# Second phase (out projection, layer norm, prototype-routed FFN): batch loops unrolled in Python, per-batch order of the engines rearranged, last batch pipelined by token half

A Trainium2 kernel in raw Bass, reviewed for correctness before it was run.

## The reference

~~~python
import numpy as np
import jax
import jax.numpy as jnp
def _softmax(x, axis=-1):
    return jax.nn.softmax(x, axis=axis)
def _gelu(x):
    return jax.nn.gelu(x, approximate=True)
def _silu(x):
    return jax.nn.silu(x)
def _sigmoid(x):
    return jax.nn.sigmoid(x)
def _layernorm(x, axis=-1, eps=1e-05):
    m = jnp.mean(x, axis=axis, keepdims=True)
    v = jnp.var(x, axis=axis, keepdims=True)
    return (x - m) / jnp.sqrt(v + eps)
def _scatter_add(tgt, idx, src, axis=0):
    return tgt.at[idx].add(src)
def _segment_sum(src, seg, n):
    return jax.ops.segment_sum(src, seg, n)
kernel_name = 'mk_xattn_ffn_d1_seqx_r2_00abdd'
def setup_inputs(seed: int=0):
    np.random.seed(seed)
    _w = jnp.asarray
    def _rec_inputs():
        import jax
        import jax.numpy as jnp
        _rk = jax.random.key(seed)
        x = -0.0002928 + 1 * jax.random.normal(jax.random.fold_in(_rk, 1), (8, 224, 512), jnp.float32)
        _lenS = 224 - jax.random.randint(jax.random.fold_in(_rk, 7), (8,), 0, max(1, 224 // 4) + 1, jnp.int32)
        _lenS2 = 750 - jax.random.randint(jax.random.fold_in(_rk, 8), (8,), 0, max(1, 750 // 4) + 1, jnp.int32)
        _ctx_1024P = jax.random.normal(jax.random.fold_in(_rk, 11), (8, 16, 512), jnp.float32)
        _ctx_1024c = jax.random.dirichlet(jax.random.fold_in(_rk, 511), 0.3 * jnp.ones((16,), jnp.float32), (8, 750))
        _ctx_1024t = jnp.einsum('bsk,bkd->bsd', _ctx_1024c, _ctx_1024P)
        _ctx_1024t = _ctx_1024t * jax.lax.rsqrt(jnp.mean(jnp.square(_ctx_1024t)) + 1e-12) * 0.953939
        ctx_1024 = -1.39393e-06 + 0.999914 * (_ctx_1024t + 0.3 * jax.random.normal(jax.random.fold_in(_rk, 611), (8, 750, 512), jnp.float32))
        fside_1xSxS2_0 = 0.000675642 + 1.00031 * jax.random.normal(jax.random.fold_in(_rk, 12), (1, 224, 750), jnp.float32)
        _validS = jnp.arange(224)[None, :] < _lenS[:, None]
        _validS2 = jnp.arange(750)[None, :] < _lenS2[:, None]
        _causal = jnp.tril(jnp.ones((224, 224), dtype=bool))
        mask_BxS2_bk0 = jnp.logical_not(jnp.broadcast_to(_validS2[:, :], (8, 750)))
        return (x, ctx_1024, fside_1xSxS2_0, mask_BxS2_bk0)
    x, ctx_1024, fside_1xSxS2_0, mask_BxS2_bk0 = _rec_inputs()
    def _L0_xattn_setup():
        import jax, jax.numpy as jnp
        import numpy as np
        EMBED_DIM = 512
        NUM_HEADS = 16
        HEAD_DIM = EMBED_DIM // NUM_HEADS
        SCALING = float(HEAD_DIM * 1.0) ** (-0.5)
        NEG_INF = float(np.finfo(np.float32).min)
        key = jax.random.key(seed)
        ks = jax.random.split(key, 8)
        B, T, S, E = (2, 1024, 1024, EMBED_DIM)
        return {'query': jax.random.normal(ks[0], (B, T, E), jnp.float32), 'key': jax.random.normal(ks[1], (B, S, E), jnp.float32), 'value': jax.random.normal(ks[2], (B, S, E), jnp.float32), 'attn_bias': jax.random.normal(ks[3], (1, T, S), jnp.float32), 'key_padding_mask': jax.random.randint(ks[4], (B, S), 0, 2).astype(bool), 'in_proj_w': jax.random.normal(ks[5], (3 * E, E), jnp.float32) * E ** (-0.5), 'in_proj_b': jnp.zeros((3 * E,), jnp.float32), 'out_proj_w': jax.random.normal(ks[6], (E, E), jnp.float32) * E ** (-0.5), 'out_proj_b': jnp.zeros((E,), jnp.float32)}
    _L0_xattn_all = _L0_xattn_setup()
    _L0_xattn_in = {k: v for k, v in _L0_xattn_all.items() if k in ('in_proj_w', 'in_proj_b', 'out_proj_w', 'out_proj_b')}
    del _L0_xattn_all
    def _L0_ffn_setup():
        import jax, jax.numpy as jnp
        import numpy as np
        IN_DIM, OUT_DIM, N_PROTO, RANK = (512, 512, 32, 16)
        key = jax.random.key(seed)
        ks = jax.random.split(key, 5)
        x = jax.random.normal(ks[0], (2, 2048, IN_DIM), dtype=jnp.float32)
        prototypes = jax.random.normal(ks[1], (N_PROTO, IN_DIM), dtype=jnp.float32) * 0.02
        B = jax.random.normal(ks[2], (N_PROTO, RANK, IN_DIM), dtype=jnp.float32) * 0.02
        A = jax.random.normal(ks[3], (N_PROTO, OUT_DIM, RANK), dtype=jnp.float32) * 0.02
        bias = jnp.zeros((N_PROTO, OUT_DIM), dtype=jnp.float32)
        temp = jnp.asarray(1.0, dtype=jnp.float32)
        return {'x': x, 'prototypes': prototypes, 'B': B, 'A': A, 'bias': bias, 'temp': temp}
    _L0_ffn_all = _L0_ffn_setup()
    _L0_ffn_in = {k: v for k, v in _L0_ffn_all.items() if k in ('prototypes', 'B', 'A', 'bias', 'temp')}
    del _L0_ffn_all
    return {'x': x, 'ctx_1024': ctx_1024, 'fside_1xSxS2_0': fside_1xSxS2_0, 'mask_BxS2_bk0': mask_BxS2_bk0, 'L0_xattn_in_proj_w': _L0_xattn_in['in_proj_w'], 'L0_xattn_in_proj_b': _L0_xattn_in['in_proj_b'], 'L0_xattn_out_proj_w': _L0_xattn_in['out_proj_w'], 'L0_xattn_out_proj_b': _L0_xattn_in['out_proj_b'], 'L0_ffn_prototypes': _L0_ffn_in['prototypes'], 'L0_ffn_B': _L0_ffn_in['B'], 'L0_ffn_A': _L0_ffn_in['A'], 'L0_ffn_bias': _L0_ffn_in['bias'], 'L0_ffn_temp': _L0_ffn_in['temp']}
def reference(x, ctx_1024, fside_1xSxS2_0, mask_BxS2_bk0, L0_xattn_in_proj_w, L0_xattn_in_proj_b, L0_xattn_out_proj_w, L0_xattn_out_proj_b, L0_ffn_prototypes, L0_ffn_B, L0_ffn_A, L0_ffn_bias, L0_ffn_temp):
    import jax
    import jax.numpy as jnp
    def _L0_xattn_ref(query, key, value, attn_bias, key_padding_mask, in_proj_w, in_proj_b, out_proj_w, out_proj_b):
        import jax, jax.numpy as jnp
        import numpy as np
        EMBED_DIM = 512
        NUM_HEADS = 16
        HEAD_DIM = EMBED_DIM // NUM_HEADS
        SCALING = float(HEAD_DIM * 1.0) ** (-0.5)
        NEG_INF = float(np.finfo(np.float32).min)
        B, T, E = query.shape
        S = key.shape[1]
        H, D = (NUM_HEADS, HEAD_DIM)
        w_q, w_k, w_v = (in_proj_w[:E], in_proj_w[E:2 * E], in_proj_w[2 * E:])
        b_q, b_k, b_v = (in_proj_b[:E], in_proj_b[E:2 * E], in_proj_b[2 * E:])
        q = (query @ w_q.T + b_q).reshape(B, T, H, D)
        k = (key @ w_k.T + b_k).reshape(B, S, H, D)
        v = (value @ w_v.T + b_v).reshape(B, S, H, D)
        scores = jnp.einsum('bthd,bshd->bhts', q * SCALING, k)
        scores = scores + attn_bias[None]
        scores = jnp.where(key_padding_mask[:, None, None, :], NEG_INF, scores)
        attn = jax.nn.softmax(scores, axis=-1)
        out = jnp.einsum('bhts,bshd->bthd', attn, v).reshape(B, T, E)
        return out @ out_proj_w.T + out_proj_b
    def _L0_ffn_ref(x, prototypes, B, A, bias, temp):
        import jax, jax.numpy as jnp
        import numpy as np
        IN_DIM, OUT_DIM, N_PROTO, RANK = (512, 512, 32, 16)
        lead = x.shape[:-1]
        xf = x.reshape(-1, IN_DIM)
        x2 = jnp.sum(xf * xf, axis=1, keepdims=True)
        p2 = jnp.sum(prototypes * prototypes, axis=1)
        d2 = x2 + p2[None, :] - 2.0 * (xf @ prototypes.T)
        dists = jnp.sqrt(jnp.maximum(d2, 0.0))
        t = jnp.maximum(jnp.abs(temp), 0.1)
        w = jax.nn.softmax(-dists / t, axis=1)
        topw, topi = jax.lax.top_k(w, 2)
        topw = topw / jnp.sum(topw, axis=1, keepdims=True)
        out = jnp.zeros((xf.shape[0], OUT_DIM), dtype=xf.dtype)
        for tslot in range(2):
            idx = topi[:, tslot]
            wt = topw[:, tslot:tslot + 1]
            h = jnp.einsum('nri,ni->nr', B[idx], xf)
            y = jnp.einsum('nor,nr->no', A[idx], h) + bias[idx]
            out = out + wt * y
        return out.reshape(*lead, OUT_DIM)
    x = x + _L0_xattn_ref(_layernorm(x, axis=-1), ctx_1024, ctx_1024, fside_1xSxS2_0, mask_BxS2_bk0, L0_xattn_in_proj_w, L0_xattn_in_proj_b, L0_xattn_out_proj_w, L0_xattn_out_proj_b)
    x = x + _L0_ffn_ref(_layernorm(x, axis=-1), L0_ffn_prototypes, L0_ffn_B, L0_ffn_A, L0_ffn_bias, L0_ffn_temp)
    return x
_drawn_inputs = setup_inputs
def setup_inputs(seed=0):
    import zlib
    import numpy as np
    out = dict(_drawn_inputs(seed))
    spreads = {'L0_xattn_in_proj_b': (0.0, 0.1),
     'L0_xattn_out_proj_b': (0.0, 0.1),
     'L0_ffn_bias': (0.0, 0.1)}
    factors = {}
    for name, (base, spread) in spreads.items():
        noise = np.random.default_rng([zlib.crc32(name.encode()), seed]).standard_normal(out[name].shape)
        drawn = base * np.exp(spread * noise) if base else spread * noise
        out[name] = jnp.asarray(drawn.astype(out[name].dtype))
    for name, factor in factors.items():
        out[name] = (out[name] * factor).astype(out[name].dtype)
    return out
~~~

## The kernel before

This version passed the check below.

Parts that the change does not touch are left out, as marked.

~~~python
import itertools
import numpy as np
from contextlib import ExitStack
import concourse.bass as bass
from concourse import mybir
F32 = mybir.dt.float32
F32R = mybir.dt.float32r
U8 = mybir.dt.uint8
ALU = mybir.AluOpType
ACT = mybir.ActivationFunctionType
AX = mybir.AxisListType
P = 128
B, T, E = 8, 224, 512
S = 750
H, D = 16, 32
NP, RK = 32, 16
KT = E // P
HG = P // D
NG = H // HG
TC = 2
TW = T // TC
ST = 6
SW = S // ST
SH = (376, 374)
SO = (0, 376)
UG = HG * TC
UB = H * TC
SCALE = float(D) ** -0.5
EPS = 1e-5
FMAX = float(np.finfo(np.float32).max)
# ... lines 31 to 42 left out
def rsqrt_refined(nc, eng, sd, veps, r, t, sem, n):
    nc.vector.reciprocal(r[:, :], sd[:, :]).then_inc(sem, 1)
    eng.wait_ge(sem, n + 1)
    nc.vector.tensor_tensor(t[:, 0, :], r[:, :], r[:, :], ALU.mult).then_inc(sem, 1)
    eng.wait_ge(sem, n + 2)
    nc.vector.tensor_tensor(t[:, 1, :], t[:, 0, :], veps[:, :], ALU.mult).then_inc(sem, 1)
    eng.wait_ge(sem, n + 3)
    nc.vector.tensor_scalar(t[:, 2, :], t[:, 1, :], -0.5, 1.5, ALU.mult, ALU.add).then_inc(sem, 1)
    eng.wait_ge(sem, n + 4)
    nc.vector.tensor_tensor(t[:, 3, :], t[:, 2, :], r[:, :], ALU.mult).then_inc(sem, 1)
    eng.wait_ge(sem, n + 5)
def cut(tensor, at, shape):
    flat = tensor[:, :, :].rearrange("p a b -> p (a b)")
    return flat[0:shape[0], at:at + shape[1] * shape[2]].rearrange("p (a b) -> p a b", a=shape[1])
HC = 376
HALF_AT = (0, S - HC)
K_AT = (0, 2)
UNITS = B * UB
BT = ST // 2
NSC = 4
CHUNKS_AT = (1, 3, 4, 6, 7, 9, 11, 12, 14, 15, 17, 19)
MASKED = 2.0 ** 127
BIAS_MAX = 2.0 ** 126
KEYS, VALUES, QUERIES = "keys", "values", "queries"
KEY_TILES = [(KEYS, i) for i in range(2 * NG)]
VALUE_TILES = [(VALUES, s) for s in range(ST)]
QUERY_TILES = [(QUERIES, j) for j in range(NG // 2)]
FIRST_TILES = KEY_TILES + QUERY_TILES + VALUE_TILES
NEXT_TILES = KEY_TILES[0:NG] + VALUE_TILES[0:3] + QUERY_TILES + KEY_TILES[NG:] + VALUE_TILES[3:]
NT = len(FIRST_TILES)
HALF_A_TILES = (2 * NG + NG // 2 + 3, NG + 3)
STEPS = {KEYS: 3 * KT, VALUES: 3 * KT, QUERIES: 6 * KT}
WEIGHT = {KEYS: 171, VALUES: 231, QUERIES: 110}
X_AT = (3, 4)
# ... lines 77 to 101 left out
CUTS = [None] + [step_shares(b) for b in range(1, B)]
# ... lines 103 to 111 left out
class Shared:
    def __init__(self, nc, ctx):
        def sb(name, shape, dt=F32):
            return ctx.enter_context(nc.sbuf_tensor(name, shape, dt))
# ... lines 116 to 126 left out
        self.at_loaded = ctx.enter_context(nc.semaphore("at_loaded"))
        self.xr_loaded = ctx.enter_context(nc.semaphore("xr_loaded"))
        self.bo_loaded = ctx.enter_context(nc.semaphore("bo_loaded"))
        self.at_hi_ready = ctx.enter_context(nc.semaphore("at_hi_ready"))
        self.at_ready = ctx.enter_context(nc.semaphore("at_ready"))
        self.xb_ready = ctx.enter_context(nc.semaphore("xb_ready"))
        self.attn_stored = [ctx.enter_context(nc.semaphore(f"attn_stored{p}")) for p in range(2)]
# ... lines 134 to 136 left out
def split_attended(eng, sh, at_loaded, xr_loaded, loads, b, passed):
    eng.wait_ge(at_loaded, 16 * loads)
    apart(eng, passed)
    eng.tensor_scalar(sh.at_hi[:, :, :], sh.at_in, 1.0, 0.0, ALU.mult, ALU.add).then_inc(sh.at_hi_ready, 1)
    eng.wait_ge(sh.at_hi_ready, b + 1)
    eng.tensor_tensor(sh.at_lo[:, :, :], sh.at_in, sh.at_hi[:, :, :].bitcast(F32), ALU.subtract)\
# ... lines 143 to 148 left out
def weave(nc, x, ctx_t, bias, mask, w_in_t, b_in, bv, b_out, scratch, attn_t, w_dram, sh):
    with ExitStack() as ctx:
        def sb(name, shape, dt=F32):
            return ctx.enter_context(nc.sbuf_tensor(name, shape, dt))
        def sem(name):
            return ctx.enter_context(nc.semaphore(name))
        def ps(name, shape):
            return ctx.enter_context(nc.psum_tensor(name, shape, F32))
# ... lines 157 to 159 left out
        NBLK = 3
        MROW = NBLK * D
# ... lines 162 to 260 left out
        def _(eng):
# ... lines 262 to 285 left out
            def load_keys(n):
# ... lines 287 to 290 left out
                r, before = key_staging(b, NG + g)
                eng.wait_ge(k_stored[r], 32 * (before + 1))
                r, before = query_staging(b, g // 2)
                eng.wait_ge(q_stored[r], 32 * (before + 1))
                if g < 2:
                    eng.dma_start(k_st[p][MROW:MROW + 1, :, :].bitcast(F32),
# ... lines 297 to 373 left out
        def _(eng):
# ... lines 375 to 378 left out
            def split(b, f, k):
                src = ctx_raw[:, f * KT + k, :]
                eng.wait_ge(ctx_loaded[f], 16 * b)
                if k == 0:
                    eng.wait_ge(acc_ready, NT * (b - 1) + (HALF_A_TILES[b > 1] if f == 0 else NT))
                eng.tensor_scalar(ctx_hi[f][:, k, :], src, 1.0, 0.0, ALU.mult, ALU.add).then_inc(ctx_hi_done[f], 1)
                eng.wait_ge(ctx_hi_done[f], KT * b + k + 1)
                eng.tensor_tensor(ctx_lo[f][:, k, :], src, ctx_hi[f][:, k, :].bitcast(F32), ALU.subtract)\
# ... lines 387 to 412 left out
            eng.wait_ge(mask_loaded, 16)
            eng.tensor_scalar(mask_f[:, 0, :], mask_u8[:, :], MASKED, 0.0, ALU.mult, ALU.add).then_inc(mask_ready, 1)
            root(1)
            for k in range(KT):
# ... lines 417 to 444 left out
        def _(eng):
            def high_tile(b, n):
                kind, i = tiles_of(b)[n]
                src = acc[n % 2]
                if kind == KEYS:
                    f, g = divmod(i, NG)
                    r, before = key_staging(b, i)
                    if before:
                        eng.wait_ge(k_stored[r], 32 * before)
                    eng.wait_ge(acc_ready, NT * b + n + 1)
                    nc.scalar.activation(k_hi[r][:, 0:SH[f]], src[:, 0:SH[f]], ACT.Identity,
                                         bias=bias_col[:, NG + g:NG + g + 1]).then_inc(k_hi_ready, 1)
                if kind == QUERIES:
                    r, before = query_staging(b, i)
                    if before:
                        eng.wait_ge(q_stored[r], 32 * before)
                    eng.wait_ge(acc_ready, NT * b + n + 1)
                    for m in range(2):
# ... lines 463 to 465 left out
            def high_x(b, c, src):
# ... lines 467 to 469 left out
                nc.scalar.activation(xt_hi[:, :, c * TW:(c + 1) * TW],
                                     src[:, 0:KT * TW].rearrange("p (k t) -> p k t", k=KT),
                                     ACT.Copy).then_inc(xt_hi_ready, 1)
            def exp(w):
                eng.wait_ge(added, w + 1)
# ... lines 475 to 477 left out
            def copy(w):
# ... lines 479 to 482 left out
                nc.scalar.activation(probs_sb[q % 2][0:SW, h * ST + BT:(h + 1) * ST, :],
                                     prob_ps[1][0:SW, 0:BT * TW].rearrange("p (s t) -> p s t", s=BT),
                                     ACT.Copy).then_inc(prob_copied[1], 1)
            def sums_out(n):
                eng.wait_ge(out_ready, n + 1)
                nc.scalar.activation(rsum_t[:, :], out_ps[:, 256:256 + T], ACT.Copy).then_inc(rsum_t_ready, 1)
            def high_queries(k):
                eng.wait_ge(wq_loaded[k], 16)
                nc.scalar.activation(w_hi[0][:, k, :], w_stage[0][:, k, :], ACT.Copy, scale=-SCALE)\
                    .then_inc(wq_hi_ready, 1)
            def high_values(k):
                eng.wait_ge(wv_loaded[k], 16)
                nc.scalar.activation(w_hi[2][:, k, :], w_stage[2][:, k, :], ACT.Copy).then_inc(wv_hi_ready, 1)
            for k in range(KT):
                eng.wait_ge(wk_loaded[k], 16)
                nc.scalar.activation(w_hi[1][:, k, :], w_stage[1][:, k, :], ACT.Copy).then_inc(wk_hi_ready, 1)
                eng.wait_ge(ctx0_loaded[0][k], 16)
                nc.scalar.activation(ctx_hi[0][:, k, :], ctx_raw[:, k, :], ACT.Copy).then_inc(ctx_hi_done[0], 1)
            eng.wait_ge(bias_col_loaded, 16)
            for n in range(NT):
# ... lines 503 to 541 left out
        def _(eng):
            def low_tile(b, n):
                kind, i = tiles_of(b)[n]
                src = acc[n % 2]
                if kind == KEYS:
# ... lines 547 to 549 left out
                    nc.vector.scalar_tensor_tensor(
                        k_lo[r][:, 0:SH[f]], src[:, 0:SH[f]], bias_col[:, NG + g:NG + g + 1],
                        k_hi[r][:, 0:SH[f]].bitcast(F32), ALU.add, ALU.subtract).then_inc(k_ready, 1)
                elif kind == VALUES:
                    if b >= 2:
# ... lines 555 to 580 left out
            def x_variance(b):
# ... lines 582 to 584 left out
                eng.wait_ge(stat_step, 2 * TC * (b + 1))
                nc.vector.tensor_scalar(veps[:, :], mv[:, :, 1], EPS, None, ALU.add).then_inc(veps_ready, 1)
            def newton(b):
                eng.wait_ge(root_ready, b + 1)
                nc.vector.tensor_tensor(nwt[:, 0, :], rstd[:, :], rstd[:, :], ALU.mult).then_inc(newton_step, 1)
                eng.wait_ge(newton_step, 4 * b + 1)
                nc.vector.tensor_tensor(nwt[:, 1, :], nwt[:, 0, :], veps[:, :], ALU.mult).then_inc(newton_step, 1)
                eng.wait_ge(newton_step, 4 * b + 2)
                nc.vector.tensor_scalar(nwt[:, 2, :], nwt[:, 1, :], -0.5, 1.5, ALU.mult, ALU.add)\
                    .then_inc(newton_step, 1)
                eng.wait_ge(newton_step, 4 * b + 3)
                nc.vector.tensor_tensor(nwt[:, 3, :], nwt[:, 2, :], rstd[:, :], ALU.mult).then_inc(newton_step, 1)
            def normalise(b, c):
                eng.wait_ge(newton_step, 4 * b + 4)
                nc.vector.tensor_scalar(x_in[:, c, :], x_in[:, c, :], mv[:, c, 0:1], nwt[:, 3, c:c + 1],
                                        ALU.subtract, ALU.mult).then_inc(xn_ready, 1)
            def low_queries(k):
                eng.wait_ge(wq_hi_ready, k + 1)
# ... lines 603 to 605 left out
            def low_values(k):
                eng.wait_ge(wv_hi_ready, k + 1)
                nc.vector.tensor_tensor(w_lo[2][:, k, :], w_stage[2][:, k, :], w_hi[2][:, k, :].bitcast(F32),
                                        ALU.subtract).then_inc(wv_ready, 1)
            def negate_bias(c):
                eng.wait_ge(bias_loaded, 16)
# ... lines 612 to 644 left out
            for k in range(KT):
                eng.wait_ge(wk_hi_ready, k + 1)
                nc.vector.tensor_tensor(w_lo[1][:, k, :], w_stage[1][:, k, :], w_hi[1][:, k, :].bitcast(F32),
                                        ALU.subtract).then_inc(wk_ready, 1)
                eng.wait_ge(ctx_hi_done[0], k + 1)
                nc.vector.tensor_tensor(ctx_lo[0][:, k, :], ctx_raw[:, k, :], ctx_hi[0][:, k, :].bitcast(F32),
                                        ALU.subtract).then_inc(ctx_ready[0], 1)
            eng.wait_ge(bias_col_loaded, 16)
            nc.vector.tensor_scalar(nbq[:, :], bias_col[:, 0:NG], -SCALE, None, ALU.mult).then_inc(nbq_ready, 1)
            eng.wait_ge(nbq_ready, 1)
            for n in range(NT):
# ... lines 656 to 723 left out
        def _(eng):
# ... lines 725 to 727 left out
            PASSES = ((0, 0), (0, 1), (1, 0))
            def project_steps(b, m0, m1):
                first = 0
                for n, (kind, i) in enumerate(tiles_of(b)):
                    pos, end = NT * b + n, first + STEPS[kind]
                    for m in range(max(m0, first), min(m1, end)):
                        r = m - first
                        k, (a, c) = r // 3 % KT, PASSES[r % 3]
                        if r == 0 and pos >= 2:
                            before, count = tile_count(pos - 2)
                            eng.wait_ge(evacuated[before], count)
                        if kind == KEYS:
                            f, g = divmod(i, NG)
# ... lines 741 to 773 left out
            def score(w):
# ... lines 775 to 788 left out
                nc.tensor.matmul(score_ps[:, at + mid[0]:at + mid[1]], q_st[p][:, h, c * TW:(c + 1) * TW],
                                 k_st[p][:, h, mid[0]:mid[1]], start=True, stop=True).then_inc(score_ready, 1)
            def turn(w, j):
                if j == 0:
# ... lines 793 to 858 left out
def finish(nc, x, attn_t, protos, protos_t, f_bias, temp, out, sh):
    with ExitStack() as ctx:
        def sb(name, shape, dt=F32):
            return ctx.enter_context(nc.sbuf_tensor(name, shape, dt))
        def sem(name):
            return ctx.enter_context(nc.semaphore(name))
        def ps(name, shape):
            return ctx.enter_context(nc.psum_tensor(name, shape, F32))
        PM = P // RK
        MT = NP // PM
# ... lines 869 to 952 left out
        route_t_ready = sem("route_t_ready")
        wide_ps_ready = sem("wide_ps_ready")
        h_ps_ready = sem("h_ps_ready")
        h_ready = sem("h_ready")
        gated_ready = sem("gated_ready")
        g_hi_ready = sem("g_hi_ready")
        g_ready = sem("g_ready")
        y_ps_ready = sem("y_ps_ready")
        y_ready = sem("y_ready")
        y_stored = [sem(f"y_stored{c}") for c in range(TC)]
        TOPS = 10
        LAST = B - 1
        block = ctx.enter_context(nc.Block())
        @block.sync
        def _(eng):
            for started in (*y_stored,):
                eng.sem_inc(started, 1)
            def store(b):
                for c in range(TC):
                    eng.wait_ge(y_ready, 1 + TC * b + c + 1)
                    eng.dma_start(out[b, c * TW:(c + 1) * TW, :], y_out[c][:, :]).then_inc(y_stored[c], 16)
            eng.dma_start(pt_stage[:, :, :], protos_t.rearrange("(k p) n -> p k n", p=P)).then_inc(small_loaded, 16)
            eng.dma_start(protos_sb[:, :], protos).then_inc(small_loaded, 16)
            for r in range(4):
                eng.dma_start(bst_raw[r * NP:(r + 1) * NP, :], f_bias).then_inc(small_loaded, 16)
            eng.dma_start(temp_col[:, :], temp.partition_broadcast(TW)).then_inc(small_loaded, 16)
            with eng.Fori(0, B) as b:
                store(b)
            for c in range(TC):
                eng.wait_ge(y_stored[c], 1 + 16 * B)
        @block.gpsimd
        def _(eng):
            eng.iota(iota[:, :], [[1, NP]], 0, 0, allow_small_or_imprecise_dtypes=True).then_inc(iota_ready, 1)
            def split(b, at_loaded, xr_loaded, loads, settled=True):
                eng.wait_ge(o_ready, 1 + TC * b)
                if settled:
                    eng.wait_ge(y2_ready, b)
                split_attended(eng, sh, at_loaded, xr_loaded, loads, b, passed)
                eng.wait_ge(x1_ready, 1 + TC * b)
                add_output_bias(eng, sh)
            def load(b):
                eng.wait_ge(xb_ready, b)
                load_attended(eng, sh, x, attn_t, b, at_more_loaded, xr_more_loaded)
            split(1, sh.at_loaded, sh.xr_loaded, 2, False)
            for p in range(2):
                eng.wait_ge(sh.attn_stored[p], 1 + 16 * B * NG // 2)
            load(2)
            with eng.Fori(2, B - 1) as b:
                split(b, at_more_loaded, xr_more_loaded, b - 1)
                load(b + 1)
            split(B - 1, at_more_loaded, xr_more_loaded, B - 2)
        @block.scalar
        def _(eng):
            for started in (wide_ready, g_hi_ready, x2_ready):
                eng.sem_inc(started, 1)
            def deviation(b):
                eng.wait_ge(veps_ready, b + 1)
                nc.scalar.activation(sd[:, :], veps[:, :], ACT.Sqrt).then_inc(sd_ready, 1)
            deviation(0)
            eng.wait_ge(small_loaded, 16 * 7)
            nc.scalar.activation(pt_hi[:, :, :], pt_stage[:, :, :], ACT.Copy).then_inc(small_step, 1)
            nc.scalar.activation(bst_hi[:, :], bst_raw[:, :], ACT.Copy).then_inc(small_step, 1)
            nc.scalar.activation(squares[0:NP, :], protos_sb[:, :], ACT.Square, accum_out=p2[:, :])\
                .then_inc(p2_ready, 1)
            eng.wait_ge(p2_ready, 1)
            def norm(b):
                eng.wait_ge(y2_ready, b + 1)
                for c in range(TC):
                    eng.wait_ge(yt_ps_ready, TC * b + c + 1)
                    nc.scalar.activation(yt_hi[:, :, c * TW:(c + 1) * TW],
                                         tr[c][:, 0:KT * TW].rearrange("p (k t) -> p k t", k=KT),
                                         ACT.Copy).then_inc(yt_hi_ready, 1)
                for c in range(TC):
                    eng.wait_ge(x2_ready, 1 + TC * b + c)
                    nc.scalar.activation(squares[:, :], y2[:, c, :], ACT.Square,
                                         accum_out=x2[:, c:c + 1]).then_inc(x2_ready, 1)
            def copy_h(b, j):
                eng.wait_ge(h_ps_ready, 2 * b + j + 1)
                nc.scalar.activation(h_sb[:, 2 * j:2 * j + 2, :],
                                     h_ps[j][:, 0:2 * T].rearrange("p (m t) -> p m t", m=2),
                                     ACT.Copy).then_inc(h_ready, 1)
            def distance_root(b):
                eng.wait_ge(d2_ready, b + 1)
                nc.scalar.activation(dist[:, :, :], d2[:, :, :], ACT.Sqrt).then_inc(dist_ready, 1)
            def second_weight(b):
                eng.wait_ge(gap_ready, b + 1)
                nc.scalar.activation(ez[:, :], gap[:, :], ACT.Exp, scale=inv_t[:, 0:1]).then_inc(ez_ready, 1)
            def widen_route(b):
                eng.wait_ge(route_ready, b + 1)
                nc.scalar.activation(route_wide[:, :, :, :],
                                     route[:, :, :].unsqueeze(3).broadcast_to([TW, TC, NP, RK]),
                                     ACT.Copy).then_inc(wide_ready, 1)
            def route_part(b):
                copy_h(b, 0)
                distance_root(b)
                copy_h(b, 1)
                second_weight(b)
                widen_route(b)
            def experts(b):
                eng.wait_ge(route_ps_ready, 1 + b + 1)
                nc.scalar.activation(route_t[:, :], route_ps[:, 0:T], ACT.Copy).then_inc(route_t_ready, 1)
                eng.wait_ge(gated_ready, b + 1)
                nc.scalar.activation(g_hi[:, :, :], gated[:, :, :], ACT.Copy).then_inc(g_hi_ready, 1)
            norm(0)
            distance_root(0)
            eng.wait_ge(small_ready, 1)
            second_weight(0)
            widen_route(0)
            deviation(1)
            copy_h(0, 0)
            copy_h(0, 1)
            norm(1)
            experts(0)
            route_part(1)
            with eng.Fori(1, LAST) as b:
                deviation(b + 1)
                norm(b + 1)
                experts(b)
                route_part(b + 1)
            eng.wait_ge(y_ps_ready, TC * LAST)
            experts(LAST)
        @block.vector
        def _(eng):
            for started in (x1_ready, y_ready):
                eng.sem_inc(started, 1)
            def small_first():
                eng.wait_ge(small_step, 2)
                nc.vector.tensor_tensor(pt_lo[:, :, :], pt_stage[:, :, :], pt_hi[:, :, :].bitcast(F32), ALU.subtract)\
                    .then_inc(pt_ready, 1)
                eng.wait_ge(p2_ready, 1)
            def small_later():
                for r in range(4):
                    rows = slice(r * NP, (r + 1) * NP)
                    if r % 2 == 0:
                        nc.vector.tensor_copy(bst[rows, :], bst_hi[rows, :].bitcast(F32))
                    else:
                        nc.vector.tensor_tensor(bst[rows, :], bst_raw[rows, :], bst_hi[rows, :].bitcast(F32),
                                                ALU.subtract)
                nc.vector.tensor_scalar(t_neg[:, :], temp_col[:, :], -1.0, 0.1, ALU.mult, ALU.max)\
                    .then_inc(small_step, 1)
                eng.wait_ge(small_step, 3)
                nc.vector.tensor_tensor(t_abs[:, :], temp_col[:, :], t_neg[:, :], ALU.max).then_inc(small_step, 1)
                eng.wait_ge(small_step, 4)
                nc.vector.reciprocal(inv_t[:, :], t_abs[:, :]).then_inc(small_ready, 1)
                eng.wait_ge(iota_ready, 1)
            def residual(b, c):
                if c == 0:
                    eng.wait_ge(xb_ready, b + 1)
                eng.wait_ge(o_ready, 1 + TC * b + c + 1)
                nc.vector.tensor_tensor(x1_of(b)[:, c, :], big[c][0:TW, :], xb[:, c, :], ALU.add)\
                    .then_inc(x1_ready, 1)
            def x1_of(b):
                return x1[:, bass.DynSlice(b, 1), :, :].rearrange("t b c e -> t (b c) e")
            def norm(b):
                eng.wait_ge(x1_ready, 1 + TC * (b + 1))
                layer_norm_stats(nc, eng, x1_of(b), stats, mv, veps, ln_step, 9 * b, passed)\
                    .then_inc(veps_ready, 1)
            def normalise(b):
                eng.wait_ge(sd_ready, b + 1)
                rsqrt_refined(nc, eng, sd, veps, rstd, nwt, ln_step, 9 * b + 4)
                for c in range(TC):
                    last = nc.vector.tensor_scalar(y2[:, c, :], x1_of(b)[:, c, :], mv[:, c, 0:1],
                                                   nwt[:, 3, c:c + 1], ALU.subtract, ALU.mult)
                last.then_inc(y2_ready, 1)
            def yt_low(b):
                for c in range(TC):
                    eng.wait_ge(yt_hi_ready, TC * b + c + 1)
                    nc.vector.tensor_tensor(yt_lo[:, :, c * TW:(c + 1) * TW],
                                            tr[c][:, 0:KT * TW].rearrange("p (k t) -> p k t", k=KT),
                                            yt_hi[:, :, c * TW:(c + 1) * TW].bitcast(F32), ALU.subtract)\
                        .then_inc(yt_ready, 1)
            def routing_dot(b):
                eng.wait_ge(dot_ps_ready, b + 1)
                nc.vector.tensor_scalar(dot[:, :], dot_ps[0:NP, 0:T], -2.0, p2[:, 0:1], ALU.mult, ALU.add)\
                    .then_inc(dot_ready, 1)
            def routing(b):
# ... lines 1129 to 1135 left out
                eng.wait_ge(dist_ready, b + 1)
                nc.vector.tensor_scalar(near[:, :, :], dist[:, :, :], -1.0, None, ALU.mult).then_inc(top_step, 1)
                eng.wait_ge(top_step, n + 1)
                apart(eng, passed)
                for c in range(TC):
                    nc.vector.max(top[:, c, :], near[:, c, :]).then_inc(top_step, 1)
                eng.wait_ge(top_step, n + 3)
                nc.vector.tensor_tensor(gap[:, :], top[:, :, 1], top[:, :, 0], ALU.subtract).then_inc(gap_ready, 1)
                for c in range(TC):
                    nc.vector.max_index(top_at[:, c, :], top[:, c, :], near[:, c, :]).then_inc(top_step, 1)
                eng.wait_ge(top_step, n + 5)
                nc.vector.tensor_copy(top_f[:, :, :], top_at[:, :, 0:2]).then_inc(top_step, 1)
                eng.wait_ge(ez_ready, b + 1)
                nc.vector.tensor_scalar(ez1[:, :], ez[:, :], 1.0, None, ALU.add).then_inc(top_step, 1)
                eng.wait_ge(top_step, n + 7)
                nc.vector.reciprocal(wt[:, 0, :], ez1[:, :]).then_inc(top_step, 1)
                eng.wait_ge(top_step, n + 8)
                nc.vector.tensor_tensor(wt[:, 1, :], wt[:, 0, :], ez[:, :], ALU.mult).then_inc(top_step, 1)
                eng.wait_ge(top_step, n + 9)
                for j in range(2):
                    for c in range(TC):
                        last = nc.vector.tensor_scalar(pick[:, j, c, :], iota[:, :], top_f[:, c, j:j + 1],
                                                       wt[:, j, c:c + 1], ALU.is_equal, ALU.mult)
                last.then_inc(top_step, 1)
                eng.wait_ge(top_step, n + 10)
# ... lines 1161 to 1169 left out
                nc.vector.tensor_tensor(route_st[:, :, 2:4, :], route[:, :, :].unsqueeze(2).broadcast_to(two),
                                        route_st[:, :, 0:2, :].bitcast(F32), ALU.subtract)\
                    .then_inc(route_st_ready, 1)
            def gate(b):
                eng.wait_ge(h_ready, 2 * b + 2)
                eng.wait_ge(g_hi_ready, 1 + b)
                for c in range(TC):
                    eng.wait_ge(wide_ps_ready, TC * b + c + 1)
                    last = nc.vector.tensor_tensor(gated[:, :, c * TW:(c + 1) * TW],
                                                   big[c][:, 0:MT * TW].rearrange("p (m t) -> p m t", m=MT),
                                                   h_sb[:, :, c * TW:(c + 1) * TW], ALU.mult)
                last.then_inc(gated_ready, 1)
            def gated_low(b):
                eng.wait_ge(g_hi_ready, 1 + b + 1)
                nc.vector.tensor_tensor(g_lo[:, :, :], gated[:, :, :], g_hi[:, :, :].bitcast(F32), ALU.subtract)\
                    .then_inc(g_ready, 1)
            def result(b, c):
                eng.wait_ge(y_ps_ready, TC * b + c + 1)
                eng.wait_ge(y_stored[c], 1 + 16 * b)
                nc.vector.tensor_tensor(y_out[c][:, :], h_ps[c][0:TW, :], x1_of(b)[:, c, :], ALU.add)\
                    .then_inc(y_ready, 1)
            residual(0, 0)
            residual(0, 1)
            norm(0)
            normalise(0)
            small_first()
            yt_low(0)
            routing_dot(0)
            small_later()
            residual(1, 0)
            routing(0)
            residual(1, 1)
            norm(1)
            normalise(1)
            def turn_of(b, before):
                if before:
                    residual(b + 1, 0)
                    residual(b + 1, 1)
                    norm(b + 1)
                    normalise(b + 1)
                    result(b - 1, 0)
                yt_low(b + 1)
                if before:
                    result(b - 1, 1)
                gate(b)
                gated_low(b)
                routing_dot(b + 1)
                routing(b + 1)
            turn_of(0, False)
            with eng.Fori(1, LAST) as b:
                turn_of(b, True)
            result(LAST - 1, 0)
            gate(LAST)
            gated_low(LAST)
            result(LAST - 1, 1)
            for c in range(TC):
                result(LAST, c)
        @block.tensor
        def _(eng):
            for started in (o_ready, route_ps_ready):
                eng.sem_inc(started, 1)
            def three_passes(out_ap, left, right, tiles, first=True, last=True):
                n = 0
                for k in range(tiles):
                    for a, c in ((0, 0), (0, 1), (1, 0)):
                        ins = nc.tensor.matmul(out_ap, left(a, k), right(c, k), start=(first and n == 0),
                                               stop=(last and n == 3 * tiles - 1))
                        n += 1
                return ins
            def w_of(j):
                return lambda a, k: (w_hi, w_lo)[a][j][:, k, :]
            def project_out(b, c, first=False):
                if c == 0:
                    eng.wait_ge(at_ready, b + 1)
                if not first:
                    eng.wait_ge(x1_ready, 1 + TC * (b - 1) + c + 1)
                    if not isinstance(b, int) or b > 1:
                        eng.wait_ge(gated_ready, b - 1)
                three_passes(big[c][0:TW, :], lambda a, k: (at_hi, at_lo)[a][:, k, c * TW:(c + 1) * TW], w_of(0), NG)\
                    .then_inc(o_ready, 1)
            def transpose_y(b):
                eng.wait_ge(y2_ready, b + 1)
                for c in range(TC):
                    for k in range(KT):
                        last = nc.tensor.transpose(tr[c][:, k * TW:(k + 1) * TW], y2[:, c, k * P:(k + 1) * P],
                                                   ident[0:TW, 0:TW])
                    last.then_inc(yt_ps_ready, 1)
            def distances(b):
                eng.wait_ge(yt_ready, TC * (b + 1))
                three_passes(dot_ps[0:NP, 0:T], lambda a, k: (pt_hi, pt_lo)[a][:, k, :],
                             lambda c, k: (yt_hi, yt_lo)[c][:, k, :], KT).then_inc(dot_ps_ready, 1)
            def down(b, j):
                for m in range(2):
                    tile = 2 * j + m
                    last = three_passes(h_ps[j][:, m * T:(m + 1) * T],
                                        lambda a, k: (w_hi, w_lo)[a][1][:, k, tile * P:(tile + 1) * P],
                                        lambda c, k: (yt_hi, yt_lo)[c][:, k, :], KT)
                last.then_inc(h_ps_ready, 1)
            def transpose_dot(b):
                eng.wait_ge(dot_ready, b + 1)
                apart(eng, passed)
                for c in range(TC):
                    last = nc.tensor.transpose(dot_ps[0:TW, 256 + c * NP:256 + (c + 1) * NP],
                                               dot[:, c * TW:(c + 1) * TW], ident[0:NP, 0:NP])
                last.then_inc(dot_t_ready, 1)
            def transpose_routes(b, before):
                eng.wait_ge(wide_ready, 1 + b + 1)
                for c in range(TC):
                    if before is not None:
                        eng.wait_ge(x1_ready, before + c + 1)
                    for m in range(MT):
                        last = nc.tensor.transpose(
                            big[c][:, m * TW:(m + 1) * TW],
                            route_wide[:, c, m * PM:(m + 1) * PM, :].rearrange("t n r -> t (n r)"),
                            ident[0:TW, 0:TW])
                    last.then_inc(wide_ps_ready, 1)
                eng.wait_ge(route_st_ready, 2 * b + 2)
                for c in range(TC):
                    last = nc.tensor.transpose(route_ps[:, c * TW:(c + 1) * TW],
                                               route_st[:, c, :, :].rearrange("t r n -> t (r n)").bitcast(F32),
                                               ident[0:TW, 0:TW])
                last.then_inc(route_ps_ready, 1)
            def up(b, c):
                if c == 0:
                    eng.wait_ge(route_t_ready, b + 1)
                    eng.wait_ge(g_ready, b + 1)
                three_passes(h_ps[c][0:TW, :], lambda a, k: (g_hi, g_lo)[a][:, k, c * TW:(c + 1) * TW],
                             w_of(2), MT, last=False)
                nc.tensor.matmul(h_ps[c][0:TW, :], route_t[:, c * TW:(c + 1) * TW], bst[:, :],
                                 start=False, stop=True).then_inc(y_ps_ready, 1)
            def turn_of(b, before):
                if before:
                    for c in range(TC):
                        project_out(b + 1, c)
                eng.wait_ge(h_ready, 2 * b + 2)
                if before:
                    for c in range(TC):
                        up(b - 1, c)
                transpose_y(b + 1)
                transpose_routes(b, 1 + TC * (b + 1))
                distances(b + 1)
                if before:
                    eng.wait_ge(y_ready, 1 + TC * b)
                down(b + 1, 0)
                transpose_dot(b + 1)
                down(b + 1, 1)
            for c in range(TC):
                project_out(0, c, True)
            transpose_y(0)
            eng.wait_ge(pt_ready, 1)
            distances(0)
            project_out(1, 0)
            transpose_dot(0)
            project_out(1, 1)
            for j in range(2):
                down(0, j)
            eng.wait_ge(small_ready, 1)
            turn_of(0, False)
            with eng.Fori(1, LAST) as b:
                turn_of(b, True)
            eng.wait_ge(h_ready, 2 * LAST + 2)
            up(LAST - 1, 0)
            transpose_routes(LAST, None)
            up(LAST - 1, 1)
            eng.wait_ge(y_ready, 1 + TC * LAST)
            for c in range(TC):
                up(LAST, c)
def build(nc, x, ctx_t, bias, mask, w_in_t, b_in, bv, w_out_t, b_out, protos, protos_t, fb_t, fa_t, f_bias, temp,
          out):
    scratch = {
        "q": nc.dram_tensor("q_parts", [B, 2, E, T], F32, kind="Internal").ap(),
        "k": nc.dram_tensor("k_parts", [B, 2, E, S], F32, kind="Internal").ap(),
        "v": nc.dram_tensor("v_all", [B, NG, SW, ST, P], F32, kind="Internal").ap(),
        "mask": nc.dram_tensor("mask_rows", [B, S], F32, kind="Internal").ap(),
    }
    attn_t = nc.dram_tensor("attn_t", [B, E, T], F32, kind="Internal").ap()
    with ExitStack() as ctx:
        sh = Shared(nc, ctx)
        weave(nc, x, ctx_t, bias, mask, w_in_t, b_in, bv, b_out, scratch, attn_t, (w_out_t, fb_t, fa_t), sh)
        finish(nc, x, attn_t, protos, protos_t, f_bias, temp, out, sh)
def kernel(**inputs):
# ... lines 1351 to 1373 left out
    for name, a in laid.items():
        a = np.ascontiguousarray(a)
        arrays[f"in_{name}"] = a
        args.append(nc.dram_tensor(f"in_{name}", a.shape, mybir.dt.from_np(a.dtype), kind="ExternalInput").ap())
    out = nc.dram_tensor("out", (B, T, E), F32, kind="ExternalOutput").ap()
# ... lines 1379 to 1382 left out
~~~

## The change

The change replaces the hardware loops over batches in `finish` with Python loops, so that waits become constants and each engine's order can differ at the ends. It pulls the next batch's projection, layer norm and distances forward, and splits `routing` so that the top-2 weights are computed after the next norm has been issued. `down` and `up` get finer waits per PSUM bank. The last batch's gate, rounding and up-projection run per token half on three new semaphores, so the tail overlaps.

~~~diff
--- before.py
+++ after.py
@@ -958,8 +958,11 @@
         g_hi_ready = sem("g_hi_ready")
         g_ready = sem("g_ready")
         y_ps_ready = sem("y_ps_ready")
         y_ready = sem("y_ready")
+        tail_gated = sem("tail_gated")
+        tail_g_hi = sem("tail_g_hi")
+        tail_g = sem("tail_g")
         y_stored = [sem(f"y_stored{c}") for c in range(TC)]
         TOPS = 10
         LAST = B - 1
         block = ctx.enter_context(nc.Block())
@@ -975,9 +978,9 @@
             eng.dma_start(protos_sb[:, :], protos).then_inc(small_loaded, 16)
             for r in range(4):
                 eng.dma_start(bst_raw[r * NP:(r + 1) * NP, :], f_bias).then_inc(small_loaded, 16)
             eng.dma_start(temp_col[:, :], temp.partition_broadcast(TW)).then_inc(small_loaded, 16)
-            with eng.Fori(0, B) as b:
+            for b in range(B):
                 store(b)
             for c in range(TC):
                 eng.wait_ge(y_stored[c], 1 + 16 * B)
         @block.gpsimd
@@ -996,9 +999,9 @@
             split(1, sh.at_loaded, sh.xr_loaded, 2, False)
             for p in range(2):
                 eng.wait_ge(sh.attn_stored[p], 1 + 16 * B * NG // 2)
             load(2)
-            with eng.Fori(2, B - 1) as b:
+            for b in range(2, B - 1):
                 split(b, at_more_loaded, xr_more_loaded, b - 1)
                 load(b + 1)
             split(B - 1, at_more_loaded, xr_more_loaded, B - 2)
         @block.scalar
@@ -1041,37 +1044,46 @@
                 eng.wait_ge(route_ready, b + 1)
                 nc.scalar.activation(route_wide[:, :, :, :],
                                      route[:, :, :].unsqueeze(3).broadcast_to([TW, TC, NP, RK]),
                                      ACT.Copy).then_inc(wide_ready, 1)
-            def route_part(b):
-                copy_h(b, 0)
-                distance_root(b)
-                copy_h(b, 1)
-                second_weight(b)
-                widen_route(b)
-            def experts(b):
+            def route_turned(b):
                 eng.wait_ge(route_ps_ready, 1 + b + 1)
                 nc.scalar.activation(route_t[:, :], route_ps[:, 0:T], ACT.Copy).then_inc(route_t_ready, 1)
+            def experts(b):
                 eng.wait_ge(gated_ready, b + 1)
                 nc.scalar.activation(g_hi[:, :, :], gated[:, :, :], ACT.Copy).then_inc(g_hi_ready, 1)
             norm(0)
             distance_root(0)
             eng.wait_ge(small_ready, 1)
             second_weight(0)
-            widen_route(0)
             deviation(1)
             copy_h(0, 0)
+            widen_route(0)
             copy_h(0, 1)
             norm(1)
-            experts(0)
-            route_part(1)
-            with eng.Fori(1, LAST) as b:
-                deviation(b + 1)
-                norm(b + 1)
+            for b in range(LAST):
+                route_turned(b)
                 experts(b)
-                route_part(b + 1)
-            eng.wait_ge(y_ps_ready, TC * LAST)
-            experts(LAST)
+                distance_root(b + 1)
+                second_weight(b + 1)
+                if b + 2 < B:
+                    deviation(b + 2)
+                    copy_h(b + 1, 0)
+                    widen_route(b + 1)
+                    copy_h(b + 1, 1)
+                    norm(b + 2)
+                else:
+                    copy_h(b + 1, 0)
+                    copy_h(b + 1, 1)
+                    widen_route(b + 1)
+            eng.wait_ge(y_ps_ready, TC * (LAST - 1) + 1)
+            for c in range(TC):
+                eng.wait_ge(tail_gated, c + 1)
+                if c == 1:
+                    eng.wait_ge(y_ps_ready, TC * LAST)
+                nc.scalar.activation(g_hi[:, :, c * TW:(c + 1) * TW], gated[:, :, c * TW:(c + 1) * TW], ACT.Copy)\
+                    .then_inc(tail_g_hi, 1)
+            route_turned(LAST)
         @block.vector
         def _(eng):
             for started in (x1_ready, y_ready):
                 eng.sem_inc(started, 1)
@@ -1101,9 +1113,9 @@
                 eng.wait_ge(o_ready, 1 + TC * b + c + 1)
                 nc.vector.tensor_tensor(x1_of(b)[:, c, :], big[c][0:TW, :], xb[:, c, :], ALU.add)\
                     .then_inc(x1_ready, 1)
             def x1_of(b):
-                return x1[:, bass.DynSlice(b, 1), :, :].rearrange("t b c e -> t (b c) e")
+                return x1[:, b, :, :]
             def norm(b):
                 eng.wait_ge(x1_ready, 1 + TC * (b + 1))
                 layer_norm_stats(nc, eng, x1_of(b), stats, mv, veps, ln_step, 9 * b, passed)\
                     .then_inc(veps_ready, 1)
@@ -1144,8 +1156,10 @@
                 for c in range(TC):
                     nc.vector.max_index(top_at[:, c, :], top[:, c, :], near[:, c, :]).then_inc(top_step, 1)
                 eng.wait_ge(top_step, n + 5)
                 nc.vector.tensor_copy(top_f[:, :, :], top_at[:, :, 0:2]).then_inc(top_step, 1)
+            def routing_weights(b):
+                n = TOPS * b
                 eng.wait_ge(ez_ready, b + 1)
                 nc.vector.tensor_scalar(ez1[:, :], ez[:, :], 1.0, None, ALU.add).then_inc(top_step, 1)
                 eng.wait_ge(top_step, n + 7)
                 nc.vector.reciprocal(wt[:, 0, :], ez1[:, :]).then_inc(top_step, 1)
@@ -1187,8 +1201,19 @@
                 eng.wait_ge(y_ps_ready, TC * b + c + 1)
                 eng.wait_ge(y_stored[c], 1 + 16 * b)
                 nc.vector.tensor_tensor(y_out[c][:, :], h_ps[c][0:TW, :], x1_of(b)[:, c, :], ALU.add)\
                     .then_inc(y_ready, 1)
+            def tail_gate(c):
+                eng.wait_ge(h_ready, 2 * LAST + 2)
+                eng.wait_ge(wide_ps_ready, TC * LAST + c + 1)
+                nc.vector.tensor_tensor(gated[:, :, c * TW:(c + 1) * TW],
+                                        big[c][:, 0:MT * TW].rearrange("p (m t) -> p m t", m=MT),
+                                        h_sb[:, :, c * TW:(c + 1) * TW], ALU.mult).then_inc(tail_gated, 1)
+            def tail_low(c):
+                eng.wait_ge(tail_g_hi, c + 1)
+                nc.vector.tensor_tensor(g_lo[:, :, c * TW:(c + 1) * TW], gated[:, :, c * TW:(c + 1) * TW],
+                                        g_hi[:, :, c * TW:(c + 1) * TW].bitcast(F32), ALU.subtract)\
+                    .then_inc(tail_g, 1)
             residual(0, 0)
             residual(0, 1)
             norm(0)
             normalise(0)
@@ -1199,30 +1224,34 @@
             residual(1, 0)
             routing(0)
             residual(1, 1)
             norm(1)
+            routing_weights(0)
             normalise(1)
-            def turn_of(b, before):
-                if before:
-                    residual(b + 1, 0)
-                    residual(b + 1, 1)
-                    norm(b + 1)
-                    normalise(b + 1)
-                    result(b - 1, 0)
-                yt_low(b + 1)
-                if before:
+            yt_low(1)
+            for b in range(LAST):
+                if b:
                     result(b - 1, 1)
                 gate(b)
+                routing_dot(b + 1)
                 gated_low(b)
-                routing_dot(b + 1)
+                if b + 2 < B:
+                    residual(b + 2, 0)
                 routing(b + 1)
-            turn_of(0, False)
-            with eng.Fori(1, LAST) as b:
-                turn_of(b, True)
-            result(LAST - 1, 0)
-            gate(LAST)
-            gated_low(LAST)
+                if b + 2 < B:
+                    residual(b + 2, 1)
+                    norm(b + 2)
+                routing_weights(b + 1)
+                if b + 2 < B:
+                    normalise(b + 2)
+                result(b, 0)
+                if b + 2 < B:
+                    yt_low(b + 2)
+            tail_gate(0)
+            tail_gate(1)
+            tail_low(0)
             result(LAST - 1, 1)
+            tail_low(1)
             for c in range(TC):
                 result(LAST, c)
         @block.tensor
         def _(eng):
@@ -1257,27 +1286,34 @@
             def distances(b):
                 eng.wait_ge(yt_ready, TC * (b + 1))
                 three_passes(dot_ps[0:NP, 0:T], lambda a, k: (pt_hi, pt_lo)[a][:, k, :],
                              lambda c, k: (yt_hi, yt_lo)[c][:, k, :], KT).then_inc(dot_ps_ready, 1)
-            def down(b, j):
-                for m in range(2):
-                    tile = 2 * j + m
-                    last = three_passes(h_ps[j][:, m * T:(m + 1) * T],
-                                        lambda a, k: (w_hi, w_lo)[a][1][:, k, tile * P:(tile + 1) * P],
-                                        lambda c, k: (yt_hi, yt_lo)[c][:, k, :], KT)
-                last.then_inc(h_ps_ready, 1)
+            def down(b, j, m):
+                if m == 0:
+                    if b >= 2:
+                        eng.wait_ge(y_ready, 1 + TC * (b - 2) + j + 1)
+                    if b == 1:
+                        eng.wait_ge(h_ready, j + 1)
+                tile = 2 * j + m
+                last = three_passes(h_ps[j][:, m * T:(m + 1) * T],
+                                    lambda a, k: (w_hi, w_lo)[a][1][:, k, tile * P:(tile + 1) * P],
+                                    lambda c, k: (yt_hi, yt_lo)[c][:, k, :], KT)
+                if m == 1:
+                    last.then_inc(h_ps_ready, 1)
             def transpose_dot(b):
                 eng.wait_ge(dot_ready, b + 1)
                 apart(eng, passed)
                 for c in range(TC):
                     last = nc.tensor.transpose(dot_ps[0:TW, 256 + c * NP:256 + (c + 1) * NP],
                                                dot[:, c * TW:(c + 1) * TW], ident[0:NP, 0:NP])
                 last.then_inc(dot_t_ready, 1)
-            def transpose_routes(b, before):
+            def transpose_routes(b):
                 eng.wait_ge(wide_ready, 1 + b + 1)
                 for c in range(TC):
-                    if before is not None:
-                        eng.wait_ge(x1_ready, before + c + 1)
+                    if b < LAST:
+                        eng.wait_ge(x1_ready, 1 + TC * (b + 1) + c + 1)
+                    else:
+                        eng.wait_ge(gated_ready, LAST)
                     for m in range(MT):
                         last = nc.tensor.transpose(
                             big[c][:, m * TW:(m + 1) * TW],
                             route_wide[:, c, m * PM:(m + 1) * PM, :].rearrange("t n r -> t (n r)"),
@@ -1288,32 +1324,23 @@
                     last = nc.tensor.transpose(route_ps[:, c * TW:(c + 1) * TW],
                                                route_st[:, c, :, :].rearrange("t r n -> t (r n)").bitcast(F32),
                                                ident[0:TW, 0:TW])
                 last.then_inc(route_ps_ready, 1)
-            def up(b, c):
-                if c == 0:
+            def up(b, c, m0=0, m1=MT):
+                if m0 == 0:
+                    if b < LAST:
+                        eng.wait_ge(h_ready, 2 * (b + 1) + c + 1)
+                        eng.wait_ge(g_ready, b + 1)
+                    else:
+                        eng.wait_ge(y_ready, 1 + TC * (LAST - 1) + c + 1)
+                        eng.wait_ge(tail_g, c + 1)
+                three_passes(h_ps[c][0:TW, :],
+                             lambda a, k: (g_hi, g_lo)[a][:, m0 + k, c * TW:(c + 1) * TW],
+                             lambda a, k: (w_hi, w_lo)[a][2][:, m0 + k, :], m1 - m0, first=(m0 == 0), last=False)
+                if m1 == MT:
                     eng.wait_ge(route_t_ready, b + 1)
-                    eng.wait_ge(g_ready, b + 1)
-                three_passes(h_ps[c][0:TW, :], lambda a, k: (g_hi, g_lo)[a][:, k, c * TW:(c + 1) * TW],
-                             w_of(2), MT, last=False)
-                nc.tensor.matmul(h_ps[c][0:TW, :], route_t[:, c * TW:(c + 1) * TW], bst[:, :],
-                                 start=False, stop=True).then_inc(y_ps_ready, 1)
-            def turn_of(b, before):
-                if before:
-                    for c in range(TC):
-                        project_out(b + 1, c)
-                eng.wait_ge(h_ready, 2 * b + 2)
-                if before:
-                    for c in range(TC):
-                        up(b - 1, c)
-                transpose_y(b + 1)
-                transpose_routes(b, 1 + TC * (b + 1))
-                distances(b + 1)
-                if before:
-                    eng.wait_ge(y_ready, 1 + TC * b)
-                down(b + 1, 0)
-                transpose_dot(b + 1)
-                down(b + 1, 1)
+                    nc.tensor.matmul(h_ps[c][0:TW, :], route_t[:, c * TW:(c + 1) * TW], bst[:, :],
+                                     start=False, stop=True).then_inc(y_ps_ready, 1)
             for c in range(TC):
                 project_out(0, c, True)
             transpose_y(0)
             eng.wait_ge(pt_ready, 1)
@@ -1321,18 +1348,34 @@
             project_out(1, 0)
             transpose_dot(0)
             project_out(1, 1)
             for j in range(2):
-                down(0, j)
+                down(0, j, 0)
+                down(0, j, 1)
+            transpose_y(1)
             eng.wait_ge(small_ready, 1)
-            turn_of(0, False)
-            with eng.Fori(1, LAST) as b:
-                turn_of(b, True)
-            eng.wait_ge(h_ready, 2 * LAST + 2)
-            up(LAST - 1, 0)
-            transpose_routes(LAST, None)
-            up(LAST - 1, 1)
-            eng.wait_ge(y_ready, 1 + TC * LAST)
+            for b in range(LAST):
+                transpose_routes(b)
+                distances(b + 1)
+                if b + 2 < B:
+                    project_out(b + 2, 0)
+                    transpose_dot(b + 1)
+                    project_out(b + 2, 1)
+                    down(b + 1, 0, 0)
+                else:
+                    down(b + 1, 0, 0)
+                    transpose_dot(b + 1)
+                down(b + 1, 0, 1)
+                down(b + 1, 1, 0)
+                down(b + 1, 1, 1)
+                up(b, 0)
+                if b + 2 < B:
+                    transpose_y(b + 2)
+                    up(b, 1)
+                else:
+                    up(b, 1, 0, 2)
+                    transpose_routes(LAST)
+                    up(b, 1, 2, MT)
             for c in range(TC):
                 up(LAST, c)
 def build(nc, x, ctx_t, bias, mask, w_in_t, b_in, bv, w_out_t, b_out, protos, protos_t, fb_t, fa_t, f_bias, temp,
           out):
~~~

## The check

The check is the build for the chip, then a run in the instruction-level simulator with its race detector on. The run must end, and the outputs must be finite and agree with the reference within bounds. The ways it can end:

A. it passes
B. a data race: two accesses to the same memory (SBUF, PSUM or DRAM) that nothing orders, a PSUM bank conflict among them
C. a semaphore race: a wait that different increments can meet, or an increment or clear that is not ordered with a wait and can change what the wait sees
D. deadlock or hang: instructions wait on each other for ever, whether the build finds the cycle, the simulator stops, or the run times out
E. NaN or inf turns up in an output or on the way
F. wrong values: finite, but they differ from the reference by more than the check allows
G. a read of memory that was never written or still holds another tile's data, or an access out of bounds
H. the build refuses the kernel: no space, an operand or instruction that the hardware rules do not allow, or a check of the builder such as low-precision accumulation
I. the chip stops the program with an error

## The review, before the run

**PSUM banks**

- `h_ps[j]` carries `down(b+1,j)`, then `up(b,j)`. `up` waits `h_ready` 2(b+1)+c+1, so `copy_h(b+1,c)` has read the bank.
- The next `down` waits `y_ready` 1+TC·(b-2)+j+1, so `result(b-2,j)` is done. Results run in the order (0,0),(0,1),(1,0)…, so the start value of 1 plus the count fits. `down(1,j)` waits `h_ready` j+1.
- `up(7,c)` waits `y_ready` 14 and 15, which are `result(6,0)` and `result(6,1)`.
- `big[c]`: `transpose_routes(b)` waits for `residual(b+1,c)`, at most 17, and `x1_ready` reaches 1+16. `project_out(b+2)` waits `gated_ready` b+1. `transpose_routes(7)` waits `gated_ready` 7, which is all seven `gate` calls.
- `dot_ps`: `distances(b+1)` follows `transpose_routes(b)`. That waited `wide_ready`, hence `routing_weights(b)`, hence the earlier read of the transposed distances.
- `tr[c]`: `transpose_y(b+2)` waits `y2_ready`, and `normalise(b+2)` follows `yt_low(b+1)` on Vector.
- `route_ps`: `widen_route(b+1)` follows `route_turned(b)` on Scalar.

**SBUF reuse**

- `g_hi`, `route_t`: `route_turned(b)` waits for `transpose_routes(b)`, which follows `up(b-1,1)` on PE. `experts(b)` comes after it.
- `route_st`, `g_lo`: `gated_low(b)` waits for `experts(b)`, so `transpose_routes(b)` and `up(b-1)` are over before either is rewritten.
- `yt_hi`, `yt_lo`: `transpose_y(b+2)` is issued after all four `down(b+1)` parts.
- `h_sb`: `copy_h(b+1)` follows `experts(b)`, which waited for `gate(b)`.
- `ez`, `gap`, `dist`, `d2`: each rewrite lies behind a wait of the other side. Splitting `routing` keeps `top_step` at ten per batch. `n` is redefined in `routing_weights`, and the wait for n+7 covers the `top_f` copy.
- `sd`, `veps`, `mv`: norm and normalise still alternate, four and five steps of `ln_step`.

**Tail: the place deserving least trust**

- `up(6,1,0,2)` leaves its sum open in `h_ps[1]` while `transpose_routes(7)` writes `big` and `route_ps`, which are separate tensors. The second call passes `first=False` and offsets both operands by `m0`, so it accumulates the right tiles.
- `route_t` for batch 7 must not overwrite batch 6's before `up(6,1)` ends. `transpose_routes(7)` now precedes that read, so `route_ps_ready` no longer proves it. The `y_ps_ready` wait for 14 before the second half of `g_hi` stands earlier on Scalar and closes it.
- The first half of `g_hi` needs `up(6,0)`: the wait for 13. `up(6,1)` may still read the other columns, which are disjoint. The old `yt_low` overlaps halves of `yt_hi` in the same way.
- `tail_gated`, `tail_g_hi` and `tail_g` each have one incrementing engine and reach 2.

**Deadlock walk**

- In trip b, PE passes the route transposes and the distances on earlier trips' work. `gate(b)` frees `project_out(b+2,0)`, and `routing_dot(b+1)` frees `transpose_dot(b+1)`.
- Scalar's `second_weight(b+1)` needs only `routing`. `deviation(b+2)` needs `norm(b+2)`, which now precedes `routing_weights`, so there is no cycle.
- `copy_h(b+1,0)` frees `up(b,0)`. `widen_route` then waits for `routing_weights`, which already has `ez`.
- GpSimd's `split(b+2)` needs `normalise(b+1)`, from the trip before.
- At the end, `result(6,0)` needs `up(6,0)`, which needs `copy_h(7,0)`. That is issued ahead of `widen_route(7)`. `route_turned(7)` waits on nothing in `up(7)`.

**Build, numerics**

- `x1[:, b, :, :]` gives the same [TW, TC, E] view as the dynamic slice. No large buffer is added, and the arithmetic is unchanged.
- The remaining doubt is the hidden lines of `routing`: a local such as `two` could be defined before the split, and the `x2_ready` wait is not shown.

Chances: A 87%, B 4%, C 1%, D 3%, E 0.5%, F 2%, G 0.5%, H 1.5%, I 0.5%.

Forecast: A

## The result

The version passed the check. It also gave the right result on a Trainium2 chip.

## Why

The run passed the build, the simulator and its race detector, and a chip run gave the right result. The account of why is read from the code; no run with a wait left out is shown.

**`route_t` at the tail.** On PE, batch 7's route transposes come before the last part of batch 6:

`transpose_routes(LAST)`
`up(b, 1, 2, MT)`

The bias matmul inside the second call reads `route_t`. The Scalar call `route_turned(LAST)` rewrites `route_t`, and its own wait on `route_ps_ready` is met by the earlier transposes. The guard is `eng.wait_ge(y_ps_ready, TC * LAST)`, value 14, ahead of it in Scalar's stream. Fourteen is reached only when the bias matmul of `up(6, 1)` is done. Without that wait, nothing printed would order the rewrite after the read (not run).

**`g_hi` by halves.** `up(6, 0)` reads columns `0:TW`, and `up(6, 1)` reads the rest. Half 0 is rewritten after `y_ps_ready` 13, and half 1 after 14. `g_lo` follows: each `tail_low(c)` waits `tail_g_hi`. The wait for 13 is also implied: `tail_gated` 1 comes from `tail_gate(0)`, which waits `wide_ps_ready` 15, set by transposes that PE issues after `up(6, 0)`, and matmuls finish in program order. The wait for 14 is not implied, because `up(6, 1, 2, MT)` follows those transposes.

**The open sum in `h_ps[1]`.** `up(b, 1, 0, 2)` starts the sum, the transposes write `big` and `route_ps`, and `up(b, 1, 2, MT)` continues it with `first=(m0 == 0)` false and both operands offset by `m0`. The Trainium skill's PSUM page says that a starting matmul clears the written-bits of the whole bank on the quadrants it writes. `h_ps[c]` takes 512 fp32 columns in one matmul, which is a full 2 KiB bank, so `big` and `route_ps` cannot share it if they are tensors of their own, as their names suggest (the declarations are left out). A missing `m0 +` would have given wrong sums in batch 6 (not run).

**Reuse of `h_ps[j]`.** The bank goes `down(b)`, copy, `up(b-1)`, result, `down(b+1)`.
- `up(b, c)` waits `h_ready` 2(b+1)+c+1, so `copy_h(b+1, c)` has read the bank.
- `down(b, j)` waits `y_ready` 1+2(b-2)+j+1. For b=7 that is 12 and 13, which `result(5, 0)` and `result(5, 1)` reach.
- `up(7, c)` waits 14 and 15, reached by `result(6, 0)` and `result(6, 1)`.

The counts identify results because Vector issues them in the order (0,0), (0,1), (1,0) and so on. With one less, the `y_ready` wait by itself would no longer prove the result read. Other waits ahead of these matmuls (`yt_ready` in `distances`, `dot_ready` in `transpose_dot`, `tail_g` in `up(7, c)`) are met by Vector instructions issued after the same results, so the code does not show that a fault would follow (not run).

**No cycle after `routing` was split.** Vector's order is `routing(b + 1)`, `norm(b + 2)`, `routing_weights(b + 1)`, `normalise(b + 2)`, `result(b, 0)`. Scalar's is `second_weight(b + 1)`, `deviation(b + 2)`, `copy_h(b + 1, 0)`, `widen_route(b + 1)`.
- `second_weight` needs only `gap_ready`, from `routing`.
- `deviation` needs `norm`, which comes before the wait on `ez_ready`.
- `result(b, 0)` needs `up(b, 0)`, which needs `copy_h(b + 1, 0)`, ahead of `widen_route`.

Suppose the weights were still inside `routing`, ahead of `norm`, and Scalar had `deviation` ahead of `second_weight`. Vector would wait for `ez_ready` behind a Scalar that waits for a `norm` still to come, which is a deadlock (not run).

**Earlier batches.** PE issues `up(b - 1, 1)` before `transpose_routes(b)`. `route_turned(b)`, `experts(b)` and `gated_low(b)` follow those transposes, so `route_t`, `g_hi` and `g_lo` are free when rewritten.

**Not settled.** The PSUM declarations, the start of `routing` and the middle of the weights are left out. The evidence does not say which waits are necessary, how much numerical margin there is, or whether the version is faster.

## On a chip

A simulator pass leaves open whether PSUM sharing is clean under the chip's real timing: the PSUM page of the Trainium skill says that colliding accesses are not arbitrated and that lost accumulation bits raise no error. The chip run reported here gave the right result, so neither showed in it; how many runs that covers is not shown.

## The review in hindsight

The forecast of A was right. The deciding step was the tail: "`transpose_routes(7)` now precedes that read, so `route_ps_ready` no longer proves it. The `y_ps_ready` wait for 14 before the second half of `g_hi` stands earlier on Scalar and closes it." It found the place where the usual order of transposes and up-projection is reversed, and named the wait that replaces it. The deadlock walk followed waits across PE, Vector, Scalar and GpSimd, which the split of `routing` called for.

One real flaw is the word "now". The old tail already issued `transpose_routes(LAST, None)` before `up(LAST - 1, 1)`, with `eng.wait_ge(y_ps_ready, TC * LAST)` ahead of `experts(LAST)`. The change moved that guard and split `up(6, 1)` around the transposes; the hazard itself is older.

The line on `ez`, `gap`, `dist` and `d2` gives no waits. For `gap` and `ez` they can be named: `routing_weights(b)` waits `ez_ready` before `routing(b + 1)` rewrites `gap`, and `second_weight(b + 1)` waits `gap_ready` from a `routing(b + 1)` that Vector issues after reading the old `ez`.

The open-sum step rested on "separate tensors". The ground to add is that each `h_ps[c]` fills a bank, so a separate tensor cannot lie in it.

## What to carry to other kernels

When a tail is reordered so that a producer runs ahead of an earlier batch's last reader, the producer's semaphore no longer proves the buffer free; look for a wait on the reader's own completion count and work out its value. When an accumulation is cut in two around other matmuls, check that the second part does not start afresh, that both operands carry the offset, and that no matmul or transpose between starts in the sum's bank and quadrants or writes the sum's columns there, since the PSUM page says a start there clears the sum's bits. When a routine is split and its halves move, write the engines' new orders side by side and follow each wait to its producer.
